# A change to a kernel

A Trainium2 kernel in raw Bass. Each change is traced through the code before it is run; then its result is given, and at the end why.

## The inputs

From the reference program:

~~~python
kernel_name = 'mk_early_fusion_d1_tok_img768_r4_188ae3'
~~~

The reference program's inputs, by name, type and shape:

~~~text
x: float32 [8, 3, 112, 112]
txt: float32 [8, 128, 192]
L0_tok_W: float32 [768, 192]
L0_tok_b: float32 [192]
L0_tok_positions: float32 [1, 192, 14, 14]
L0_tok_cls_embedding: float32 [1, 1, 192]
L0_attn_e: float32 [2, 512, 192]
L0_attn_p: float32 [2, 512, 192]
L0_attn_ln_w: float32 [192]
L0_attn_W_qk: float32 [12, 192]
L0_attn_W_o: float32 [192, 2304]
L0_attn_wte: float32 [50257, 192]
L0_ffn_gate_w: float32 [192, 16]
L0_ffn_gate_b: float32 [16]
L0_ffn_bias: float32 [16]
L0_ffn_Wu: float32 [16, 192, 128]
L0_ffn_bu: float32 [16, 128]
L0_ffn_Wg: float32 [16, 192, 128]
L0_ffn_bg: float32 [16, 128]
L0_ffn_Wd: float32 [16, 128, 192]
L0_ffn_bd: float32 [16, 192]
L0_ffn_sWu: float32 [192, 128]
L0_ffn_sbu: float32 [128]
L0_ffn_sWg: float32 [192, 128]
L0_ffn_sbg: float32 [128]
L0_ffn_sWd: float32 [128, 192]
L0_ffn_sbd: float32 [192]
~~~

## The kernel

This version passes the check below. Parts that the changes do not touch are left out, as marked.

~~~python
from contextlib import ExitStack
import numpy as np
import concourse.bass as bass
from concourse import mybir
F32 = mybir.dt.float32
F32R = mybir.dt.float32r
BF16 = mybir.dt.bfloat16
ALU = mybir.AluOpType
ACT = mybir.ActivationFunctionType
AX = mybir.AxisListType
P = 128
EPS = 1e-5
MASKED = -1e30
NEVER = -3e38
class Tally:
    def __init__(self, sem):
        self.sem, self.base, self.n = sem, 0, 0
    @property
    def at(self):
        return self.base + self.n
    def mark(self, ins):
        ins.then_inc(self.sem, 1)
        self.n += 1
    def restart(self, base):
        self.base, self.n = base, 0
def early_fusion_kernel(nc, x, txt, tok_W, tok_b, tok_pos, tok_cls, ln_w, W_qk, W_o, wte,
                        gate_w, gate_b, bias, Wu, bu, Wg, bg, Wd, bd, sWu, sbu, sWg, sbg, sWd, sbd, out):
    PAIRS, _, KX, _ = x.shape
    B = 2 * PAIRS
    NTXT, _, E = txt.shape
    NPOS = 49
    NIMG = 1 + NPOS
    S = NIMG + NTXT
    TAIL = S - P
    NH = W_qk.shape[1] // 2
    EB = E - P
    V = wte.shape[0]
    NE = Wu.shape[0]
    HID = Wu.shape[2]
    GRP = 4
    UPB = NH // GRP
    UPP = 2 * UPB
    SP = P + 64
    CW = 2 * S
    TT = 2 * TAIL
    COLS = [(0, P), (CW - P, P), (P, TT)]
    NCH = NH * E // P
    SCALE = float(E) ** -0.5
    WARM = 16
    WROWS = V // P
    WR = 14
    NCHUNK = WROWS // WR
    WREST = V - P * WROWS
    assert TAIL <= 64 and EB == 64 and HID == P and WROWS == WR * NCHUNK and NH == GRP * UPB
    assert PAIRS == 4 and KX == 6 and NPOS <= 64
    NT = 3 * PAIRS
    TG = NE // 2
    TOPK = 4
    ROUTE = 2.5
    NW = NE + 1
    with ExitStack() as ctx:
        def sb(name, shape, dt=F32):
            return ctx.enter_context(nc.sbuf_tensor(name, shape, dt))
        def sem(name):
            return ctx.enter_context(nc.semaphore(name))
        bank = [ctx.enter_context(nc.psum_tensor(f"bank{n}", [P, 512], F32)) for n in range(8)]
# ... lines 67 to 77 left out
        upper = sb("upper", [P, 1])
        sign = sb("sign", [P, 1])
        wtok = sb("wtok", [P, KX, E])
        postab = sb("postab", [P, E])
        tokb = sb("tokb", [P, E])
        area_a = sb("area_a", [P, 2 * NH * SP])
        area_b = sb("area_b", [P, 2 * NH * SP])
        def part_of(area, at, *shape):
            n = 1
            for d in shape[1:]:
                n *= d
            names = "abcd"[:len(shape) - 1]
            dims = {c: d for c, d in zip(names, shape[1:])}
            return area[0:shape[0], at:at + n].rearrange(f"p ({' '.join(names)}) -> p {' '.join(names)}", **dims)
        woT = sb("woT", [P, NCH, E])
        w2 = sb("w2", [P, 2, NH])
        w2a, w2b = w2[:, 0], w2[0:64, 1]
        lnw = sb("lnw", [P, E])
        gwa = sb("gwa", [P, NE])
# ... lines 97 to 102 left out
        R = sb("R", [P, NT, E])
        z = sb("z", [P, 2, 2, E])
        st = sb("st", [P, 4, 6])
        mv = sb("mv", [P, 4, 2])
        pause = sb("pause", [P, 1])
        ve = sb("ve", [P, 4])
        rs = sb("rs", [P, 4])
        xn = sb("xn", [P, 2, 2, E])
        xa = sb("xa", [P, 2, SP])
        xb = sb("xb", [P, 2, SP])
        qa = part_of(area_a, 0, P, 2, 3, NH, 64)
        qb = part_of(area_b, 0, P, 2, 3, NH, 64)
        nmax = sb("nmax", [P, 2, 6])
        psums = sb("psums", [P, 2, 6])
        rsum = sb("rsum", [P, 6])
        pm = sb("pm", [P, 2, GRP, P])
        pt = sb("pt", [P, 2, 2, S])
        pT0 = sb("pT0", [P, GRP, S])
        pT1 = sb("pT1", [P, GRP, TAIL])
        oT = sb("oT", [P, NCH, CW])
        ximg = oT[:].rearrange("p c t -> p (c t)")[:, 0:PAIRS * KX * P].rearrange("p (i k t) -> p i k t", i=PAIRS, k=KX)
# ... lines 124 to 126 left out
        cbc = sb("cbc", [P, E])
        fa = part_of(area_a, 0, P, PAIRS, CW)
        fb = part_of(area_a, PAIRS * CW, P, PAIRS, CW)
        xf = hin[:].rearrange("p b c e -> p (b c e)").rearrange("p (i t e) -> p i t e", i=PAIRS, t=3)
        lg = sb("lg", [P, NT, NE])
# ... lines 132 to 139 left out
        PAD = 8
# ... lines 141 to 152 left out
        with nc.sbuf_tensor("wacc", [P, 2, WR, E], F32) as wacc:
# ... lines 154 to 174 left out
        s_w2 = sem("s_w2")
        s_pad = sem("s_pad")
        var_ready = sem("var_ready")
        rstd_ready = sem("rstd_ready")
        z_ready = sem("z_ready")
        xn_ready = sem("xn_ready")
        xnT_psum = sem("xnT_psum")
        xnT_ready = sem("xnT_ready")
        qa_ready = sem("qa_ready")
        qb_ready = sem("qb_ready")
        scores_main = sem("scores_main")
        scores_tail = sem("scores_tail")
        max_main = sem("max_main")
        max_tail = sem("max_tail")
        exp_main = sem("exp_main")
        exp_tail = sem("exp_tail")
        prob_main = sem("prob_main")
# ... lines 192 to 237 left out
        WLOADS = 6
        DLOADS = 3
        block = ctx.enter_context(nc.Block())
        @block.sync
        def _(sp):
            TM = P - NIMG
            def text_in(n, b0, b1):
                sp.dma_start(hin[NIMG:P, b0:b1, 0, :], txt[0:TM, b0:b1, :]).then_inc(s_text[n], 16)
                sp.dma_start(hin[0:TAIL, b0:b1, 1, :], txt[TM:NTXT, b0:b1, :]).then_inc(s_text[n], 16)
# ... lines 247 to 264 left out
            def load_in(slot, up, gt):
                for c, w in enumerate((up, gt)):
                    sp.dma_start(wra[:, slot, c, :], w[0:P, :]).then_inc(w_in[slot], 16)
                    sp.dma_start(wrb[0:64, slot, c, :], w[P:E, :]).then_inc(w_in[slot], 16)
                    sp.dma_start(wrb[64:P, slot, c, :], w[P:E, :]).then_inc(w_in[slot], 16)
            def load_down(slot, dn, b1, b2):
                sp.dma_start(wdn[:, slot, :], dn).then_inc(wd_in[slot], 16)
                sp.dma_start(bcol[:, slot, 0:1], b1).then_inc(wd_in[slot], 16)
                sp.dma_start(bcol[:, slot, 1:2], b2).then_inc(wd_in[slot], 16)
            def routed_in(slot, e):
                load_in(slot, Wu[bass.ds(e, 1)].rearrange("a k h -> (a k) h"),
                        Wg[bass.ds(e, 1)].rearrange("a k h -> (a k) h"))
            def routed_down(slot, e):
                load_down(slot, Wd[bass.ds(e, 1)].rearrange("a k h -> (a k) h"),
                          bu[bass.ds(e, 1)].rearrange("a h -> h a"), bg[bass.ds(e, 1)].rearrange("a h -> h a"))
            def split_done(k):
                sp.wait_ge(wal_ready, k + 1)
                sp.wait_ge(wbs_ready, k + 1)
# ... lines 283 to 306 left out
        def _(pool):
# ... lines 308 to 349 left out
            own.mark(pool.tensor_copy(nregf[:], nregi[:]))
            pool.wait_ge(pool_own, own.at)
            own.mark(pool.tensor_tensor(nregf[:], nregf[:], shift[:], ALU.add))
            pool.wait_ge(pool_own, own.at)
            pool.memset(wts[:], 1.0).then_inc(s_const, 1)
            pool.wait_ge(s_const, 1)
            pool.memset(qb[64:P], 0.0).then_inc(s_pad, 1)
            pool.wait_ge(s_pad, 3)
            def rstd(n, count):
                pool.wait_ge(var_ready, count)
                pool.tensor_tensor(rs[:, 0:n], ve[:, 0:n], mhalf[:, 0:n], ALU.pow).then_inc(rstd_ready, 1)
            def add_rows(c):
                side = c % 2
                if c >= 2:
                    pool.wait_ge(wte_in[side], 16 * (c // 2))
                    pool.dma_start(wacc[:, side], wte_v[c], accum_op=ALU.add,
                                   max_dma_last_dim=4 * WR * E // 2).then_inc(wte_in[side], 16)
                else:
                    pool.dma_start(wacc[:, side], wte_v[c]).then_inc(wte_in[side], 16)
# ... lines 369 to 386 left out
            def x_lows(i):
                pool.wait_ge(xfT_act, 2 * i + 2)
                pool.tensor_tensor(xal[:, i], fa[:, i], xah[:, i].bitcast(F32), ALU.subtract).then_inc(x_low, 1)
                pool.wait_ge(xfT_dve, 2 * i + 2)
                pool.tensor_tensor(xbl[:, i], fb[:, i], xbh[:, i].bitcast(F32), ALU.subtract).then_inc(x_low, 1)
            for i in range(PAIRS - 1):
                rstd(3, PAIRS + i + 1)
            x_lows(0)
            x_lows(1)
            def w_low(slot, k):
                pool.wait_ge(wh_ready, 2 * k + 1)
                pool.tensor_tensor(wal[:, slot], wra[:, slot], wah[:, slot].bitcast(F32),
                                   ALU.subtract).then_inc(wal_ready, 1)
            w_low(0, 0)
            rstd(3, 2 * PAIRS)
            x_lows(2)
            x_lows(3)
            w_low(1, 1)
            with pool.Fori(0, NE // 2 - 1) as j:
                w_low(0, 2 * j + 2)
                w_low(1, 2 * j + 3)
            w_low(0, NE)
        @block.scalar
        def _(act):
            act.dma_start(wtok[:], tok_W).then_inc(s_tokw, 16)
            act.dma_start(w2[:], W_qk.rearrange("p (c h) -> p c h", c=2)).then_inc(s_small, 16)
            act.dma_start(postab[:], tok_pos).then_inc(s_pos, 16)
            act.dma_start(tokb[:], tok_b.rearrange("(a e) -> a e", a=1).broadcast_to([P, E])).then_inc(s_pos, 16)
            act.dma_start(lnw[:], ln_w.rearrange("(a e) -> a e", a=1).broadcast_to([P, E])).then_inc(s_small, 16)
            def turn_out(b, bt):
                act.wait_ge(xnT_psum, bt + 1)
                act.activation(xa[:, b, :], bank[7][:, 0:SP], ACT.Copy).then_inc(xnT_ready, 1)
                act.activation(xb[0:64, b, :], bank[7][0:64, SP:2 * SP], ACT.Copy).then_inc(xnT_ready, 1)
            def exps(u, U):
                sl = u % 2
                act.wait_ge(max_main, U + 1)
                for j in range(GRP):
                    last = act.activation(pm[:, sl, j, :], bank[0][:, j * P:(j + 1) * P], ACT.Exp,
                                          bias=nmax[:, sl, j:j + 1], accum_out=psums[:, sl, j:j + 1])
                last.then_inc(exp_main, 1)
                act.wait_ge(max_tail, U + 1)
                for k in range(2):
                    last = act.activation(pt[:, sl, k, :], bank[1][:, k * S:(k + 1) * S], ACT.Exp,
                                          bias=nmax[:, sl, 4 + k:5 + k], accum_out=psums[:, sl, 4 + k:5 + k])
                last.then_inc(exp_tail, 1)
            def prob_out(u, U):
                act.wait_ge(turned_main, U + 1)
                at = 0 if u < UPB else TAIL
                act.activation(pT0[:, :, at:at + P], bank[2][:, :].rearrange("p (j t) -> p j t", j=GRP),
                               ACT.Copy).then_inc(probT_main, 1)
            def mix_out(u, U):
                g, b = u % UPB, u // UPB
                act.wait_ge(pv_done, 3 * U + 1)
                act.activation(oT[:, 6 * g:6 * g + 2, b * S:(b + 1) * S],
                               bank[4][:, 0:2 * S].rearrange("p (j t) -> p j t", j=2), ACT.Copy).then_inc(ot_act, 1)
            def queries_b(b, bt, groups):
                for g in groups:
                    for h in range(GRP * g, GRP * g + GRP):
                        last = act.activation(qb[0:64, b, :, h, :], xb[0:64, b, :].rearrange("p (c t) -> p c t", c=3),
                                              ACT.Copy, scale=w2b[:, h:h + 1])
                    last.then_inc(qb_ready, 1)
            turn_out(0, 0)
            act.wait_ge(xnT_ready, 2)
            act.wait_ge(s_w2, 1)
            queries_b(0, 0, [0])
            turn_out(1, 1)
            queries_b(0, 0, [1])
            exps(0, 0)
            queries_b(0, 0, [2])
            act.wait_ge(xnT_ready, 4)
            queries_b(1, 1, range(UPB))
            def pair(i, last):
                U = UPP * i
                for u in range(UPP - 1):
                    exps(u + 1, U + u + 1)
                    if u >= 1:
                        mix_out(u - 1, U + u - 1)
                    if u == 3 and not last:
                        turn_out(0, 2 * i + 2)
                    prob_out(u, U + u)
                    if u == 4 and not last:
                        act.wait_ge(xnT_ready, 4 * i + 6)
                        queries_b(0, 2 * i + 2, [0, 1])
                mix_out(4, U + 4)
                if not last:
                    turn_out(1, 2 * i + 3)
                prob_out(5, U + 5)
                if not last:
                    exps(0, U + 6)
                mix_out(5, U + 5)
                if not last:
                    act.wait_ge(xnT_ready, 4 * i + 8)
                    queries_b(0, 2 * i + 2, [2])
                    queries_b(1, 2 * i + 3, range(UPB))
            with act.Fori(0, PAIRS - 1) as i:
                pair(i, False)
            pair(PAIRS - 1, True)
            act.wait_ge(avg_psum, 1)
            def features_act(i):
                act.wait_ge(xfT_psum, i + 1)
                act.activation(fa[:, i, :], bank[i % 2][:, 0:CW], ACT.Copy).then_inc(xfT_act, 1)
                act.activation(xah[:, i, :], bank[i % 2][:, 0:CW], ACT.Copy).then_inc(xfT_act, 1)
            def silu(st_, n):
                sl = n % 2
                act.wait_ge(up_ready, st_ + 1)
                if n >= 2:
                    act.wait_ge(hid_ready, st_ - 1)
                act.activation(sil[:, sl, :], bank[sl][:, 0:CW], ACT.Silu,
                               bias=bcol[:, (n // PAIRS) % 2, 0:1]).then_inc(silu_ready, 1)
            features_act(0)
            features_act(1)
            act.wait_ge(w_in[0], 16 * WLOADS)
            act.activation(wah[:, 0], wra[:, 0], ACT.Copy).then_inc(wh_ready, 1)
            act.activation(wbt[:], wrb[:, 0], ACT.Copy, scale=sign[:, 0:1]).then_inc(wh_ready, 1)
            features_act(2)
            act.wait_ge(wd_in[0], 16 * DLOADS)
# ... lines 503 to 506 left out
            def w_high(slot, loads):
                act.wait_ge(w_in[slot], 16 * WLOADS * loads)
                act.activation(wah[:, slot], wra[:, slot], ACT.Copy).then_inc(wh_ready, 1)
                act.activation(wbt[:], wrb[:, slot], ACT.Copy, scale=sign[:, 0:1]).then_inc(wh_ready, 1)
            for n in range(1, PAIRS):
                if n == 2:
                    w_high(1, 1)
                silu(n, n)
            def two_silus(j, last):
                for m in range(2 * PAIRS):
                    if m == 2:
                        w_high(0, j + 2)
                    if m == PAIRS + 2 and not last:
                        w_high(1, j + 2)
                    if m == 0:
                        act.wait_ge(wd_in[1], 16 * DLOADS * (j + 1))
                    if m == PAIRS:
                        act.wait_ge(wd_in[0], 16 * DLOADS * (j + 2))
                    silu(2 * PAIRS * j + PAIRS + m, PAIRS + m)
# ... lines 526 to 528 left out
            for q in range(NT // 4):
                act.wait_ge(wT_psum, q + 1)
                act.activation(wT[:, 4 * q:4 * q + 4, :], wT_bank[q][0:NW, :].rearrange("p (t r) -> p t r", t=4),
                               ACT.Copy).then_inc(wT_ready, 1)
            for i in range(PAIRS):
                act.wait_ge(bias_added, (3 * i + 2) // 2 + 1)
# ... lines 535 to 539 left out
        def _(pe):
            pe.wait_ge(s_const, 1)
            for _ in range(WARM):
                pe.matmul(bank[0][:, :], identb[:], cmask[:].rearrange("p (a t) -> p a t", a=1).broadcast_to([P, GRP, P]),
                          start=True, stop=True)
            def embed(i):
                pe.wait_ge(s_x[i], 16)
                for k in range(KX):
                    last = pe.matmul(emb_bank[i][:, 0:E], ximg[:, i, k, :], wtok[:, k, :], start=(k == 0), stop=(k == KX - 1))
                last.then_inc(s_embps, 1)
            pe.wait_ge(s_tokw, 16)
            embed(0)
            embed(1)
            def turn_in(b, bt, i):
                pe.wait_ge(z_ready, 2 * i + b + 1)
                if not isinstance(bt, int) or bt:
                    pe.wait_ge(xnT_ready, 2 * bt)
                pe.transpose(bank[7][:, 0:P], z[:, b, 0, 0:P], ident[:])
                pe.transpose(bank[7][:, P:SP], z[0:64, b, 1, 0:P], ident[0:64, 0:64])
                pe.transpose(bank[7][0:64, SP:SP + P], z[:, b, 0, P:E], ident[:])
                pe.transpose(bank[7][0:64, SP + P:2 * SP], z[0:64, b, 1, P:E], ident[0:64, 0:64]).then_inc(xnT_psum, 1)
            def scores(u, U):
                g, b = u % UPB, u // UPB
                h = GRP * g
                main = bank[0][:, :].rearrange("p (j t) -> p j t", j=GRP)
                if not isinstance(U, int) or U:
                    pe.wait_ge(exp_main, U)
                split = bank[0][:, :].rearrange("p (j c t) -> p j c t", j=GRP, c=2)
                pe.matmul(split, xa[:, b, 0:P], qa[:, b, 0:2, h:h + GRP, :].rearrange("p c j t -> p j c t"),
                          start=True, stop=False)
                pe.matmul(split, xb[:, b, 0:P], qb[:, b, 0:2, h:h + GRP, :].rearrange("p c j t -> p j c t"),
                          start=False, stop=False)
                pe.matmul(main, identb[:], cmask[:].rearrange("p (a t) -> p a t", a=1).broadcast_to([P, GRP, P]),
                          start=False, stop=True).then_inc(scores_main, 1)
                if not isinstance(U, int) or U:
                    pe.wait_ge(exp_tail, U)
                for k in range(2):
                    o = bank[1][:, k * S:(k + 1) * S]
                    pair_a = qa[:, b, 2, h + 2 * k:h + 2 * k + 2, :].rearrange("p j t -> p (j t)")
                    pair_b = qb[:, b, 2, h + 2 * k:h + 2 * k + 2, :].rearrange("p j t -> p (j t)")
                    pe.matmul(o, pair_a, xa[:, b, 0:S], start=(k == 0), stop=False, skip_group_check=True)
                    pe.matmul(o, pair_b, xb[:, b, 0:S], start=False, stop=(k == 1), skip_group_check=True)
                o = bank[1][:, 0:2 * S].rearrange("p (j t) -> p j t", j=2)[:, :, P:S]
                pe.matmul(o, identb[:], tmask[:, 0:TAIL].rearrange("p (a t) -> p a t", a=1).broadcast_to([P, 2, TAIL]),
                          start=False, stop=True, skip_group_check=True).then_inc(scores_tail, 1)
            def queries_in(bt, g):
                pe.wait_ge(qa_ready, UPB * bt + g + 1)
                pe.wait_ge(qb_ready, UPB * bt + g + 1)
            def turn_probs(u, U):
                sl = u % 2
                pe.wait_ge(prob_main, U + 1)
                for j in range(GRP):
                    last = pe.transpose(bank[2][:, j * P:(j + 1) * P], pm[:, sl, j, :], ident[:])
                last.then_inc(turned_main, 1)
                pe.wait_ge(prob_tail, U + 1)
                for k in range(2):
                    pe.transpose(bank[3][:, k * P:(k + 1) * P], pt[:, sl, k, 0:P], ident[:])
                    last = pe.transpose(bank[3][0:TAIL, (2 + k) * P:(3 + k) * P], pt[:, sl, k, P:S], ident[:])
                last.then_inc(turned_tail, 1)
            def mix(u, U, i):
                b = u // UPB
                tl = slice(P, S) if b == 0 else slice(0, TAIL)
                pe.wait_ge(probT_main, U + 1)
# ... lines 603 to 608 left out
                for q in range(2):
# ... lines 610 to 616 left out
                    pe.matmul(o[:, :, tl], xn[:, b, 1, 0:P], pT1[:, 2 * q:2 * q + 2, :], start=False,
                              stop=True, skip_group_check=True).then_inc(pv_done, 1)
                halves = [bank[6][64 * jj:64 * jj + 64, 0:2 * S].rearrange("p (q t) -> p q t", q=2) for jj in range(2)]
                for jj, o in enumerate(halves):
# ... lines 621 to 625 left out
            def turn_ffn(i):
                pe.wait_ge(xf_ready, i + 1)
                if i >= 2:
                    pe.wait_ge(xfT_act, 2 * (i - 1))
                    pe.wait_ge(xfT_dve, 2 * (i - 1))
                for t, (at, n) in enumerate(COLS):
                    pe.transpose(bank[i % 2][:, at:at + n], xf[0:n, i, t, 0:P], ident[0:n, 0:n])
                    last = pe.transpose(bank[2 + i % 2][:, at:at + n], xf[0:n, i, t, P:2 * P], ident[0:n, 0:n])
                last.then_inc(xfT_psum, 1)
            def gate(i):
                pe.wait_ge(xfT_act, 2 * i + 1)
                pe.wait_ge(xfT_dve, 2 * i + 1)
                if i >= 1:
                    pe.wait_ge(gate_ready, i)
                for t, (at, n) in enumerate(COLS):
                    o = bank[6][0:n, t * NE:(t + 1) * NE]
                    pe.matmul(o, fa[:, i, at:at + n], gwa[:], start=True, stop=False)
                    last = pe.matmul(o, fb[0:64, i, at:at + n], gwb[:], start=False, stop=True)
                last.then_inc(gate_psum, 1)
            def project(U, between=()):
                pe.wait_ge(ot_act, U + UPP)
                pe.wait_ge(ot_dve, 2 * (U + UPB))
                for t, (at, n) in enumerate(COLS):
                    if t == 1:
# ... lines 650 to 653 left out
                    if t >= 1:
                        last.then_inc(wo_done, 1)
                    for step, k in between[t] if between else ():
                        step(k)
            turn_in(0, 0, 0)
            turn_in(1, 1, 0)
            pe.wait_ge(s_pad, 3)
            queries_in(0, 0)
            scores(0, 0)
            embed(2)
            embed(3)
            def mean():
                pe.wait_ge(wsum_ready, 1)
                pe.wait_ge(wte_rest, 16)
                pe.wait_ge(xnT_ready, 2 * B)
                parts = [wacc[:, 0, r, :] for r in range(4)] + [wrest[:]]
                for o, at, m in ((bank[7][:, 0:1], 0, P), (bank[7][0:64, 1:2], P, 64), (bank[7][64:P, 1:2], P, 64)):
                    for k, part in enumerate(parts):
                        last = pe.matmul(o, part[:, at:at + m], vmean[:], start=(k == 0), stop=(k == len(parts) - 1))
                last.then_inc(avg_psum, 1)
            def mean_projected():
                pe.wait_ge(avg_ready, 1)
                pe.wait_ge(wbar_ready, 1)
                for c in range(3):
                    last = pe.matmul(bank[7][:, E:2 * E], avg[:, c // 2:c // 2 + 1].broadcast_to([P, P]), wbar[:, c, :],
                                     start=(c == 0), stop=(c == 2))
                last.then_inc(c_psum, 1)
            def pair(i, last):
                U = UPP * i
                for u in range(UPP - 1):
                    queries_in(2 * i + (u + 1) // UPB, (u + 1) % UPB)
                    scores(u + 1, U + u + 1)
                    if u >= 1:
                        mix(u - 1, U + u - 1, i)
                    if u == 3 and not last:
                        turn_in(0, 2 * i + 2, i + 1)
                    if u == 4 and last:
                        mean()
                    turn_probs(u, U + u)
                mix(4, U + 4, i)
                if last:
                    mean_projected()
                if not last:
                    turn_in(1, 2 * i + 3, i + 1)
                turn_probs(5, U + 5)
                if not last:
                    queries_in(2 * i + 2, 0)
                    scores(0, U + 6)
                mix(5, U + 5, i)
                if last:
                    pe.wait_ge(s_small2, 96)
                    project(U, (((turn_ffn, 0),), ((turn_ffn, 1), (gate, 0), (turn_ffn, 2)), ((gate, 1),)))
                else:
                    project(U)
# ... lines 708 to 712 left out
            def products(dst, c, i, k):
                o = dst[:, 0:CW]
                pe.matmul(o, wah[:, k, c], xah[:, i], start=True, stop=False)
                pe.matmul(o, wah[:, k, c], xal[:, i], start=False, stop=False)
                pe.matmul(o, wal[:, k, c], xah[:, i], start=False, stop=False)
                pe.matmul(o, wbs[:, k, c], xbh[:, i], start=False, stop=False)
                return pe.matmul(o, wbs[:, k, c], xbl[:, i], start=False, stop=True)
            def expert_in(k, loads, slot):
                pe.wait_ge(w_in[slot], 16 * WLOADS * loads)
                pe.wait_ge(wd_in[slot], 16 * DLOADS * loads)
                pe.wait_ge(wh_ready, 2 * k + 2)
                pe.wait_ge(wal_ready, k + 1)
                pe.wait_ge(wbs_ready, k + 1)
            def up_gate(n, st_, k):
                sl = n % 2
                if n >= 2:
                    pe.wait_ge(silu_ready, st_ - 1)
                products(bank[sl], 0, n % PAIRS, k).then_inc(up_ready, 1)
                if n >= 2:
                    pe.wait_ge(hid_ready, st_ - 1)
                products(bank[2 + sl], 1, n % PAIRS, k).then_inc(gt_ready, 1)
            def down(n, st_, k):
                sl = n % 2
                pe.wait_ge(hid_ready, st_ + 1)
                for t, (at, rows) in enumerate(COLS):
                    if n >= 2 and t != 1:
                        pe.wait_ge(acc_done, 2 * (st_ - 1) - (1 if t == 0 else 0))
                    o = bank[4 + sl][:, t * E:(t + 1) * E] if t < 2 else bank[6 + sl][0:TT, 0:E]
                    last = pe.matmul(o, hidT[:, sl, at:at + rows], wdn[:, k, :], start=True, stop=True)
                    if t >= 1:
                        last.then_inc(down_done, 1)
# ... lines 744 to 782 left out
            for r in range(NT // 2):
                pe.wait_ge(wT_ready, min(NT // 4, max(r, 1)))
                for t in (2 * r, 2 * r + 1):
                    last = pe.matmul(bias_bank[r][:, (t % 2) * E:(t % 2 + 1) * E], wT[:, t, :], bdx[:], start=True,
                                     stop=True)
                last.then_inc(bias_psum, 1)
        @block.vector
        def _(dve):
            own = Tally(dve_own)
            def link(ins):
                own.mark(ins)
                dve.wait_ge(dve_own, own.at)
            dve.memset(hin[:, :, 1, :], 0.0).then_inc(s_zero, 1)
            own.mark(dve.memset(lg[:], 0.0))
            own.mark(dve.memset(scan[:], 0.0))
            own.mark(dve.memset(mv[:], 1.0))
            dve.memset(xb[64:P], 0.0).then_inc(s_pad, 1)
            dve.memset(pT1[:], 0.0).then_inc(s_pad, 1)
            own.mark(dve.memset(R[:, 2::3, :], 0.0))
            dve.wait_ge(s_const, 1)
            own.mark(dve.reciprocal(nreg[:], nregf[:]))
            dve.wait_ge(dve_own, own.at)
            own.mark(dve.tensor_scalar(nnreg[:], nreg[:], -1.0, None, ALU.mult))
            dve.wait_ge(s_small, 32)
            dve.scalar_tensor_tensor(out=w2[:], in0=w2[:], scalar=SCALE, in1=w2[:], op0=ALU.mult,
                                     op1=ALU.mult).then_inc(s_w2, 1)
            dve.wait_ge(s_w2, 1)
            link(dve.tensor_scalar(lnw[:], lnw[:], (1.0 + EPS) ** -0.5, None, ALU.mult))
            dve.wait_ge(s_pos, 32)
            link(dve.tensor_tensor(postab[:], postab[:], tokb[:], ALU.add))
            def embeds_out(i):
                dve.wait_ge(s_embps, i + 1)
                for half in range(2):
                    rows = slice(64 * half, 64 * half + NPOS)
                    last = dve.tensor_tensor(hin[0:NPOS, 2 * i + half, 0, :], emb_bank[i][rows, 0:E], postab[rows, :], ALU.add)
                last.then_inc(s_hin, 1)
            def stats_begin(tiles, add):
                n = len(tiles)
                for t, src in enumerate(tiles):
                    own.mark(dve.bn_stats(st[0:src.shape[0], t, :], src))
                dve.wait_ge(dve_own, own.at)
                dve.memset(pause[:], 0.0)
                for t, src in enumerate(tiles):
                    own.mark(dve.bn_aggr(mv[0:src.shape[0], t, :], st[0:src.shape[0], t, :]))
                dve.wait_ge(dve_own, own.at)
                dve.tensor_scalar(ve[:, 0:n], mv[:, 0:n, 1], add, None, ALU.add).then_inc(var_ready, 1)
            def norm_begin(h):
                stats_begin([h[:, 0, 0, :], h[:, 0, 1, :], h[:, 1, 0, :], h[:, 1, 1, :]], EPS * EPS / (1.0 + EPS))
            def norm_end(i, h):
                dve.wait_ge(rstd_ready, i + 1)
                for b in range(2):
                    for t in range(2):
                        own.mark(dve.tensor_scalar(z[:, b, t, :], h[:, b, t, :], mv[:, 2 * b + t, 0:1],
                                                   rs[:, 2 * b + t:2 * b + t + 1], ALU.subtract, ALU.mult))
                    dve.wait_ge(dve_own, own.at)
                    dve.tensor_tensor(z[:, b], z[:, b], lnw[:].rearrange("p (a e) -> p a e", a=1)
                                      .broadcast_to([P, 2, E]), ALU.mult).then_inc(z_ready, 1)
            def keep(b, i):
                dve.wait_ge(z_ready, 2 * i + b + 1)
                dve.tensor_copy(xn[:, b], z[:, b]).then_inc(xn_ready, 1)
            def queries(b, bt, groups=range(UPB)):
                dve.wait_ge(xnT_ready, 2 * bt + 2)
                for h in range(GRP * groups[0], GRP * (groups[-1] + 1)):
                    last = dve.tensor_scalar(qa[:, b, :, h, :], xa[:, b, :].rearrange("p (c t) -> p c t", c=3),
                                             w2a[:, h:h + 1], None, ALU.mult)
                    if h % GRP == GRP - 1:
                        last.then_inc(qa_ready, 1)
            def maxima(u, U):
                sl = u % 2
                dve.wait_ge(scores_main, U + 1)
                dve.tensor_reduce(nmax[:, sl, 0:GRP], bank[0][:, :].rearrange("p (j t) -> p j t", j=GRP), AX.X,
                                  ALU.max, negate=True).then_inc(max_main, 1)
                dve.wait_ge(scores_tail, U + 1)
                dve.tensor_reduce(nmax[:, sl, GRP:GRP + 2], bank[1][:, 0:2 * S].rearrange("p (j t) -> p j t", j=2),
                                  AX.X, ALU.max, negate=True).then_inc(max_tail, 1)
            def divide(u, U):
                sl = u % 2
                dve.wait_ge(exp_main, U + 1)
                dve.wait_ge(exp_tail, U + 1)
                link(dve.reciprocal(rsum[:], psums[:, sl, :]))
                dve.tensor_tensor(pm[:, sl], pm[:, sl],
                                  rsum[:, 0:GRP].rearrange("p (j a) -> p j a", a=1).broadcast_to([P, GRP, P]),
                                  ALU.mult).then_inc(prob_main, 1)
                dve.tensor_tensor(pt[:, sl], pt[:, sl],
                                  rsum[:, GRP:GRP + 2].rearrange("p (j a) -> p j a", a=1).broadcast_to([P, 2, S]),
                                  ALU.mult).then_inc(prob_tail, 1)
            def tails_out(u, U):
                at = P if u < UPB else 0
                dve.wait_ge(turned_tail, U + 1)
                dve.tensor_copy(pT0[:, :, at:at + TAIL], bank[3][:, 0:2 * P].rearrange("p (j t) -> p j t", j=GRP)
                                [:, :, 0:TAIL]).then_inc(probT_tail, 1)
                dve.tensor_copy(pT1[0:TAIL, :, :], bank[3][0:TAIL, 2 * P:4 * P].rearrange("p (j t) -> p j t", j=GRP)
                                [:, :, 0:TAIL]).then_inc(probT_tail, 1)
            def mix_out(u, U):
                g, b = u % UPB, u // UPB
                dve.wait_ge(pv_done, 3 * U + 2)
                dve.tensor_copy(oT[:, 6 * g + 3:6 * g + 5, b * S:(b + 1) * S],
                                bank[5][:, 0:2 * S].rearrange("p (j t) -> p j t", j=2)).then_inc(ot_dve, 1)
                dve.wait_ge(pv_done, 3 * U + 3)
                dve.tensor_copy(oT[:, 6 * g + 2:6 * g + 6:3, b * S:(b + 1) * S],
                                bank[6][:, 0:2 * S].rearrange("p (q t) -> p q t", q=2)).then_inc(ot_dve, 1)
            def residual(i):
                for t in range(3):
                    dve.wait_ge(wo_done, 2 * i + (1 if t < 2 else 2))
                    n, m = COLS[t][1], t // 2
                    src = bank[4][:, t * E:(t + 1) * E] if t < 2 else bank[5][0:n, 0:E]
                    old = hin[:, 2 * i + t, 0, :] if t < 2 else htail[0:n, i, :]
                    dve.scalar_tensor_tensor(out=R[0:n, 3 * i + t, :], in0=src, scalar=nreg[0:n, m:m + 1], in1=old,
                                             op0=ALU.mult, op1=ALU.add).then_inc(proj_read, 1)
            def logits(i):
                dve.wait_ge(gate_psum, i + 1)
                dve.tensor_tensor(lg[:, 3 * i:3 * i + 2, :], bank[6][:, 0:2 * NE].rearrange("p (t e) -> p t e", t=2),
                                  gbb[:].rearrange("p (a e) -> p a e", a=1).broadcast_to([P, 2, NE]), ALU.add)
                dve.tensor_tensor(lg[0:TT, 3 * i + 2, :], bank[6][0:TT, 2 * NE:3 * NE], gbb[0:TT, :],
                                  ALU.add).then_inc(gate_ready, 1)
            def tiles_of(i):
                return [R[0:COLS[t][1], 3 * i + t, :] for t in range(3)]
            def correct(i):
                dve.wait_ge(proj_read, 3 * (PAIRS if i == PAIRS - 1 else PAIRS - 1))
                tiles = tiles_of(i)
                for t in range(3):
                    n, m = COLS[t][1], t // 2
                    own.mark(dve.scalar_tensor_tensor(out=tiles[t], in0=cbc[0:n, :], scalar=nnreg[0:n, m:m + 1],
                                                      in1=tiles[t], op0=ALU.mult, op1=ALU.add))
                dve.wait_ge(dve_own, own.at)
                stats_begin(tiles, EPS)
            def experts_in(i):
                dve.wait_ge(rstd_ready, PAIRS + i + 1)
                tiles = tiles_of(i)
                for t in range(3):
                    n = COLS[t][1]
                    dve.tensor_scalar(xf[0:n, i, t, 0:E], tiles[t], mv[0:n, t, 0:1], rs[0:n, t:t + 1],
                                      ALU.subtract, ALU.mult)
                    last = dve.tensor_scalar(xf[0:n, i, t, E:2 * P], tiles[t][:, P:E], mv[0:n, t, 0:1],
                                             rs[0:n, t:t + 1], ALU.subtract, ALU.mult)
                last.then_inc(xf_ready, 1)
            def w_stack(slot, k):
                dve.wait_ge(wh_ready, 2 * k + 2)
                dve.scalar_tensor_tensor(out=wbs[:, slot], in0=wrb[:, slot], scalar=upper[:, 0:1],
                                         in1=wbt[:].bitcast(F32), op0=ALU.mult, op1=ALU.add).then_inc(wbs_ready, 1)
            def fuse(n, st_):
                sl = n % 2
                dve.wait_ge(gt_ready, st_ + 1)
                dve.wait_ge(silu_ready, st_ + 1)
                if n >= 2:
                    dve.wait_ge(down_done, 2 * (st_ - 1))
                dve.scalar_tensor_tensor(out=hidT[:, sl, 0:CW], in0=bank[2 + sl][:, 0:CW],
                                         scalar=bcol[:, (n // PAIRS) % 2, 1:2], in1=sil[:, sl, :], op0=ALU.add,
                                         op1=ALU.mult).then_inc(hid_ready, 1)
            def features_out(i):
                dve.wait_ge(xfT_psum, i + 1)
                dve.tensor_copy(fb[:, i, :], bank[2 + i % 2][:, 0:CW]).then_inc(xfT_dve, 1)
                dve.tensor_copy(xbh[:, i, :], bank[2 + i % 2][:, 0:CW]).then_inc(xfT_dve, 1)
            embeds_out(0)
            dve.wait_ge(s_text[0], 48)
            dve.wait_ge(s_hin, 1)
            norm_begin(hin[:, 0:2])
            embeds_out(1)
            norm_end(0, hin[:, 0:2])
            queries(0, 0)
            keep(0, 0)
            keep(1, 0)
            dve.wait_ge(s_text[1], 64)
            dve.wait_ge(s_hin, 2)
            norm_begin(hin[:, 2:4])
            maxima(0, 0)
            embeds_out(2)
            embeds_out(3)
            queries(1, 1)
            def pair(i, last, norms):
                U = UPP * i
                for u in range(UPP - 1):
                    divide(u, U + u)
                    maxima(u + 1, U + u + 1)
                    if u >= 1:
                        mix_out(u - 1, U + u - 1)
# ... lines 959 to 977 left out
                            dve.tensor_copy(avg[:], bank[7][:, 0:2]).then_inc(avg_ready, 1)
                    if not last:
                        if u == 1:
                            norm_end(i + 1, hin[:, 2 * i + 2:2 * i + 4] if isinstance(i, int) else hin[:, bass.ds(2 * i + 2, 2)])
                        if u == 3:
                            keep(0, i + 1)
                            queries(0, 2 * i + 2, [0])
                        if u == 4:
                            queries(0, 2 * i + 2, [1, 2])
                divide(5, U + 5)
                mix_out(4, U + 4)
                tails_out(5, U + 5)
                if last:
                    dve.wait_ge(c_psum, 1)
                    link(dve.tensor_copy(cbc[:], bank[7][:, E:2 * E]))
                    correct(0)
                if not last:
                    maxima(0, U + 6)
                mix_out(5, U + 5)
                if not last:
                    keep(1, i + 1)
                    queries(1, 2 * i + 3)
                    if norms:
                        norm_begin(hin[:, bass.ds(2 * i + 4, 2)])
                else:
                    experts_in(0)
                    correct(1)
                    experts_in(1)
                    features_out(0)
# ... lines 1007 to 1014 left out
            per = UPP + (4 + 4) + 4
            with dve.Fori(0, PAIRS - 2) as i:
                own.restart(per * i + start)
                pair(i, False, True)
# ... lines 1019 to 1030 left out
            def rows(v, n):
                return v.rearrange("p (t a) -> p t a", a=1).broadcast_to([P, NT, n])
            def softmax_start():
                dve.wait_ge(gate_ready, PAIRS)
                link(dve.tensor_reduce(mx[:], lg[:], AX.X, ALU.max))
                dve.tensor_tensor(lg[:], lg[:], rows(mx[:], NE), ALU.subtract).then_inc(nmx_ready, 1)
            def softmax_end():
                dve.wait_ge(gexp, 1)
                link(dve.tensor_reduce(mx[:], sc[:], AX.X, ALU.add))
                link(dve.reciprocal(mx[:], mx[:]))
                link(dve.tensor_tensor(sc[:], sc[:], rows(mx[:], NE), ALU.mult))
                link(dve.tensor_tensor(sel[:], sc[:],
                                       rbias[:].rearrange("p (a e) -> p a e", a=1).broadcast_to([P, NT, NE]), ALU.add))
                link(dve.tensor_reduce(gs[:], sel[:].rearrange("p t (g a) -> p t g a", a=2), AX.X, ALU.add))
# ... lines 1045 to 1065 left out
            def choose_groups():
                first_four(gs, TG)
                pairs = above[:, :, 0:TG].rearrange("p t (g a) -> p t g a", a=1).broadcast_to([P, NT, TG, 2])
                link(dve.tensor_tensor(sel[:].rearrange("p t (g a) -> p t g a", a=2),
                                       sel[:].rearrange("p t (g a) -> p t g a", a=2), pairs, ALU.mult))
                link(dve.tensor_scalar(gs[:], above[:, :, 0:TG], -1.0, -NEVER, ALU.add, ALU.mult))
                pairs = gs[:].rearrange("p t (g a) -> p t g a", a=1).broadcast_to([P, NT, TG, 2])
                link(dve.tensor_tensor(sel[:].rearrange("p t (g a) -> p t g a", a=2),
                                       sel[:].rearrange("p t (g a) -> p t g a", a=2), pairs, ALU.add))
            def choose_experts():
                first_four(sel, NE)
                dve.scalar_tensor_tensor(out=wts[:, :, 0:NE], in0=above[:], scalar=ROUTE, in1=sc[:], op0=ALU.mult,
                                         op1=ALU.mult).then_inc(wts_ready, 1)
            def gather(n, st_, e):
                sl, i = n % 2, n % PAIRS
# ... lines 1081 to 1130 left out
_INS = ['x', 'txt', 'L0_tok_W', 'L0_tok_b', 'L0_tok_positions', 'L0_tok_cls_embedding', 'L0_attn_ln_w', 'L0_attn_W_qk',
# ... lines 1132 to 1134 left out
_OUTS = [((8, 178, 192), 'float32')]
def _patches(x):
    b, c, h, w = x.shape
    g = h // 16
    t = x.reshape(b, c, g, 16, g, 16).transpose(0, 2, 4, 1, 3, 5).reshape(b // 2, 2, g * g, c * 2, P)
    out = np.zeros((b // 2, P, c * 2, 2, 64), x.dtype)
    out[..., 0:g * g] = t.transpose(0, 4, 3, 1, 2)
    return out.reshape(b // 2, P, c * 2, P)
def _positions(pos):
    e, h = pos.shape[1:3]
    t = pos[0, :, 0::2, 0::2].reshape(e, -1).T
    out = np.zeros((2, 64, e), pos.dtype)
    out[:, 0:t.shape[0]] = t
    return out.reshape(P, e)
def _head_scales(w):
    out = np.zeros((P, 2, w.shape[0]), w.dtype)
    out[:, 0] = w[:, 0:P].T
    out[0:64, 1] = w[:, P:].T
    return out.reshape(P, -1)
def _head_rows(w):
    e = w.shape[0]
    t = w.T.reshape(-1, 2, e, e)
    low = t[:, :, P:].reshape(-1, 1, P, e)
    return np.concatenate([t[:, :, 0:P], low], axis=1).reshape(-1, P, e).transpose(1, 0, 2)
_LAID = {'x': _patches, 'txt': lambda t: t.transpose(1, 0, 2), 'L0_tok_W': lambda w: w.reshape(-1, P, w.shape[1]).transpose(1, 0, 2),
         'L0_tok_positions': _positions, 'L0_attn_W_qk': _head_scales, 'L0_attn_W_o': _head_rows}
def kernel(**inputs):
# ... lines 1162 to 1167 left out
    for name in _INS:
        a = _np.ascontiguousarray(_LAID[name](_np.asarray(inputs[name])) if name in _LAID else inputs[name])
        arrays[f"in_{name}_dram"] = a
        args.append(nc.dram_tensor(f"in_{name}_dram", a.shape, _mybir.dt.from_np(a.dtype), kind="ExternalInput").ap())
    for i, (shape, dtype) in enumerate(_OUTS):
        dt = _mybir.dt.from_np(_np.dtype(dtype))
        args.append(nc.dram_tensor(f"out_{i}_dram", shape, dt, kind="ExternalOutput").ap())
# ... lines 1175 to 1178 left out
~~~

## The check

Each version is built for the chip and then run in the instruction-level simulator with its race detector on. The run must end, and the outputs must be finite and agree with the reference within bounds. A version can fail by a data race, a semaphore race, a deadlock, NaN or inf, wrong values, a read of memory that it has not written, or a refusal by the build. The simulator fills memory that was never written with NaN and refuses most reads of bytes that still belong to an earlier tile. The race detector takes semaphore waits and drains, with what follows from them, as order. Queue order serves between TensorE's matmuls and transposes, except in the row-tile case below; on another engine it does not order a compute instruction's write after an earlier compute instruction's read, whatever the distance. It also counts as data races, when nothing orders them, two engines on one PSUM bank and 32-partition quadrant, reads included; two matmuls from different row tiles of one tiling mode into one bank and quadrant; and two Pool instructions in which different Q7 cores both read or both write the same 16 partitions, the cores being counted from each operand's start partition. A wait on an engine's compute instruction covers its earlier compute instructions. Most reads of SBUF or PSUM bytes last written under another tensor's name are refused, padding included.

## Change 1, to the kernel above

~~~diff
--- before.py
+++ after.py
@@ -81,7 +81,9 @@
         postab = sb("postab", [P, E])
         tokb = sb("tokb", [P, E])
         area_a = sb("area_a", [P, 2 * NH * SP])
-        area_b = sb("area_b", [P, 2 * NH * SP])
+        with nc.sbuf_tensor("area_b", [P, 2 * NH * SP], F32) as area_b:
+            pass
+        round_b = sb("round_b", [P, 2 * NH * SP], F32R)
         def part_of(area, at, *shape):
             n = 1
             for d in shape[1:]:
@@ -109,9 +111,11 @@
         rs = sb("rs", [P, 4])
         xn = sb("xn", [P, 2, 2, E])
         xa = sb("xa", [P, 2, SP])
-        xb = sb("xb", [P, 2, SP])
+        xb = sb("xb", [64, 2, SP])
+        xbu = sb("xbu", [P, 2, SP], F32R)
+        xbv = sb("xbv", [P, 2, SP], F32R)
         qa = part_of(area_a, 0, P, 2, 3, NH, 64)
-        qb = part_of(area_b, 0, P, 2, 3, NH, 64)
+        qb = part_of(round_b, 0, P, 2, 3, NH, 64)
         nmax = sb("nmax", [P, 2, 6])
         psums = sb("psums", [P, 2, 6])
         rsum = sb("rsum", [P, 6])
@@ -181,7 +185,9 @@
         xnT_psum = sem("xnT_psum")
         xnT_ready = sem("xnT_ready")
         qa_ready = sem("qa_ready")
+        qb_high = sem("qb_high")
         qb_ready = sem("qb_ready")
+        xb_low = sem("xb_low")
         scores_main = sem("scores_main")
         scores_tail = sem("scores_tail")
         max_main = sem("max_main")
@@ -353,8 +359,6 @@
             pool.wait_ge(pool_own, own.at)
             pool.memset(wts[:], 1.0).then_inc(s_const, 1)
             pool.wait_ge(s_const, 1)
-            pool.memset(qb[64:P], 0.0).then_inc(s_pad, 1)
-            pool.wait_ge(s_pad, 3)
             def rstd(n, count):
                 pool.wait_ge(var_ready, count)
                 pool.tensor_tensor(rs[:, 0:n], ve[:, 0:n], mhalf[:, 0:n], ALU.pow).then_inc(rstd_ready, 1)
@@ -416,6 +420,8 @@
             def turn_out(b, bt):
                 act.wait_ge(xnT_psum, bt + 1)
                 act.activation(xa[:, b, :], bank[7][:, 0:SP], ACT.Copy).then_inc(xnT_ready, 1)
+                act.activation(xbu[0:64, b, :], bank[7][0:64, SP:2 * SP], ACT.Copy)
+                act.activation(xbu[64:P, b, :], bank[7][0:64, SP:2 * SP], ACT.Copy)
                 act.activation(xb[0:64, b, :], bank[7][0:64, SP:2 * SP], ACT.Copy).then_inc(xnT_ready, 1)
             def exps(u, U):
                 sl = u % 2
@@ -444,7 +450,7 @@
                     for h in range(GRP * g, GRP * g + GRP):
                         last = act.activation(qb[0:64, b, :, h, :], xb[0:64, b, :].rearrange("p (c t) -> p c t", c=3),
                                               ACT.Copy, scale=w2b[:, h:h + 1])
-                    last.then_inc(qb_ready, 1)
+                    last.then_inc(qb_high, 1)
             turn_out(0, 0)
             act.wait_ge(xnT_ready, 2)
             act.wait_ge(s_w2, 1)
@@ -464,9 +470,11 @@
                     if u == 3 and not last:
                         turn_out(0, 2 * i + 2)
                     prob_out(u, U + u)
+                    if u == 3 and not last:
+                        act.wait_ge(xnT_ready, 4 * i + 6)
+                        queries_b(0, 2 * i + 2, [0])
                     if u == 4 and not last:
-                        act.wait_ge(xnT_ready, 4 * i + 6)
-                        queries_b(0, 2 * i + 2, [0, 1])
+                        queries_b(0, 2 * i + 2, [1])
                 mix_out(4, U + 4)
                 if not last:
                     turn_out(1, 2 * i + 3)
@@ -567,8 +575,9 @@
                 split = bank[0][:, :].rearrange("p (j c t) -> p j c t", j=GRP, c=2)
                 pe.matmul(split, xa[:, b, 0:P], qa[:, b, 0:2, h:h + GRP, :].rearrange("p c j t -> p j c t"),
                           start=True, stop=False)
-                pe.matmul(split, xb[:, b, 0:P], qb[:, b, 0:2, h:h + GRP, :].rearrange("p c j t -> p j c t"),
-                          start=False, stop=False)
+                for x_ in (xbu, xbv):
+                    pe.matmul(split, x_[:, b, 0:P], qb[:, b, 0:2, h:h + GRP, :].rearrange("p c j t -> p j c t"),
+                              start=False, stop=False)
                 pe.matmul(main, identb[:], cmask[:].rearrange("p (a t) -> p a t", a=1).broadcast_to([P, GRP, P]),
                           start=False, stop=True).then_inc(scores_main, 1)
                 if not isinstance(U, int) or U:
@@ -578,13 +587,16 @@
                     pair_a = qa[:, b, 2, h + 2 * k:h + 2 * k + 2, :].rearrange("p j t -> p (j t)")
                     pair_b = qb[:, b, 2, h + 2 * k:h + 2 * k + 2, :].rearrange("p j t -> p (j t)")
                     pe.matmul(o, pair_a, xa[:, b, 0:S], start=(k == 0), stop=False, skip_group_check=True)
-                    pe.matmul(o, pair_b, xb[:, b, 0:S], start=False, stop=(k == 1), skip_group_check=True)
+                    pe.matmul(o, pair_b, xbu[:, b, 0:S], start=False, stop=False, skip_group_check=True)
+                    pe.matmul(o, pair_b, xbv[:, b, 0:S], start=False, stop=(k == 1), skip_group_check=True)
                 o = bank[1][:, 0:2 * S].rearrange("p (j t) -> p j t", j=2)[:, :, P:S]
                 pe.matmul(o, identb[:], tmask[:, 0:TAIL].rearrange("p (a t) -> p a t", a=1).broadcast_to([P, 2, TAIL]),
                           start=False, stop=True, skip_group_check=True).then_inc(scores_tail, 1)
             def queries_in(bt, g):
                 pe.wait_ge(qa_ready, UPB * bt + g + 1)
                 pe.wait_ge(qb_ready, UPB * bt + g + 1)
+                if g == 0:
+                    pe.wait_ge(xb_low, bt + 1)
             def turn_probs(u, U):
                 sl = u % 2
                 pe.wait_ge(prob_main, U + 1)
@@ -657,7 +669,7 @@
                         step(k)
             turn_in(0, 0, 0)
             turn_in(1, 1, 0)
-            pe.wait_ge(s_pad, 3)
+            pe.wait_ge(s_pad, 1)
             queries_in(0, 0)
             scores(0, 0)
             embed(2)
@@ -796,7 +808,6 @@
             own.mark(dve.memset(lg[:], 0.0))
             own.mark(dve.memset(scan[:], 0.0))
             own.mark(dve.memset(mv[:], 1.0))
-            dve.memset(xb[64:P], 0.0).then_inc(s_pad, 1)
             dve.memset(pT1[:], 0.0).then_inc(s_pad, 1)
             own.mark(dve.memset(R[:, 2::3, :], 0.0))
             dve.wait_ge(s_const, 1)
@@ -847,6 +858,21 @@
                                              w2a[:, h:h + 1], None, ALU.mult)
                     if h % GRP == GRP - 1:
                         last.then_inc(qa_ready, 1)
+            def split_low(b, bt):
+                dve.wait_ge(xnT_ready, 2 * bt + 2)
+                for at in (0, 64):
+                    last = dve.tensor_tensor(xbv[at:at + 64, b, :], xb[:, b, :], xbu[0:64, b, :].bitcast(F32),
+                                             ALU.subtract)
+                last.then_inc(xb_low, 1)
+            def query_lows(b, bt, groups):
+                dve.wait_ge(xnT_ready, 2 * bt + 2)
+                for g in groups:
+                    dve.wait_ge(qb_high, UPB * bt + g + 1)
+                    for h in range(GRP * g, GRP * g + GRP):
+                        last = dve.scalar_tensor_tensor(out=qb[64:P, b, :, h, :], in0=xb[0:64, b, :].rearrange(
+                            "p (c t) -> p c t", c=3), scalar=w2b[:, h:h + 1], in1=qb[0:64, b, :, h, :].bitcast(F32),
+                            op0=ALU.mult, op1=ALU.subtract)
+                    last.then_inc(qb_ready, 1)
             def maxima(u, U):
                 sl = u % 2
                 dve.wait_ge(scores_main, U + 1)
@@ -939,16 +965,23 @@
             norm_begin(hin[:, 0:2])
             embeds_out(1)
             norm_end(0, hin[:, 0:2])
-            queries(0, 0)
+            split_low(0, 0)
+            queries(0, 0, [0])
+            query_lows(0, 0, [0])
+            queries(0, 0, [1, 2])
             keep(0, 0)
             keep(1, 0)
+            split_low(1, 1)
+            query_lows(0, 0, [1])
             dve.wait_ge(s_text[1], 64)
             dve.wait_ge(s_hin, 2)
             norm_begin(hin[:, 2:4])
             maxima(0, 0)
             embeds_out(2)
             embeds_out(3)
+            query_lows(0, 0, [2])
             queries(1, 1)
+            query_lows(1, 1, range(UPB))
             def pair(i, last, norms):
                 U = UPP * i
                 for u in range(UPP - 1):
@@ -981,8 +1014,10 @@
                             norm_end(i + 1, hin[:, 2 * i + 2:2 * i + 4] if isinstance(i, int) else hin[:, bass.ds(2 * i + 2, 2)])
                         if u == 3:
                             keep(0, i + 1)
+                            split_low(0, 2 * i + 2)
                             queries(0, 2 * i + 2, [0])
                         if u == 4:
+                            query_lows(0, 2 * i + 2, [0])
                             queries(0, 2 * i + 2, [1, 2])
                 divide(5, U + 5)
                 mix_out(4, U + 4)
@@ -995,8 +1030,12 @@
                     maxima(0, U + 6)
                 mix_out(5, U + 5)
                 if not last:
+                    query_lows(0, 2 * i + 2, [1])
                     keep(1, i + 1)
+                    split_low(1, 2 * i + 3)
+                    query_lows(0, 2 * i + 2, [2])
                     queries(1, 2 * i + 3)
+                    query_lows(1, 2 * i + 3, range(UPB))
                     if norms:
                         norm_begin(hin[:, bass.ds(2 * i + 4, 2)])
                 else:
~~~

### Trace

**Step 1. The diff, hunk by hunk.**
- `area_b` is opened and closed at once. `round_b` (F32R, same size) follows.
- `xb` shrinks to 64 partitions. `xbu` and `xbv` are new F32R `[P, 2, SP]` buffers, and `qb` views `round_b`.
- Semaphores `qb_high` and `xb_low` are new.
- Pool loses the `qb[64:P]` memset and its `s_pad` 3 wait.
- `turn_out` writes `xbu` twice from bank 7 before `xb`.
- `queries_b` marks `qb_high`. Group 0 moves to u == 3.
- `scores` uses `xbu` and `xbv` against `qb`, in banks 0 and 1. `queries_in` adds `xb_low`. PE waits `s_pad` 1.
- Vector loses the `xb[64:P]` memset and gains `split_low` and `query_lows` at the start and in `pair`.

**Step 2. Storage.** With E = 192 and EB = 64, NH is 12, SP 192, S 178. `area_b` is 2·12·192·4 = 18432 bytes and `round_b` is the same, so after the early close both names cover one range. `qb` needs 2·3·12·64 = 4608 elements, exactly the buffer. `xb` reserves the same bytes as before. The two new buffers add 2·1536 = 3072 bytes per partition, and the full total cannot be formed because allocations are left out. Could a later `area_b` view read bytes last written as `round_b`? Those views are in left-out lines. No printed line shows such a read.

**Step 3. Arithmetic.** `xbu` holds rounded x in both halves, and `xbv` holds `xb - xbu[0:64]` in both halves. `qb[0:64]` is rounded w·x, and `qb[64:P]` is w·x minus that. The `xbu` product gives xh·qh + xh·ql, and `xbv` gives xl·qh + xl·ql. Their sum is the former 64-row product, up to the rounding of small residuals. In bank 1, only k = 0 has `start=True`; k = 1 finds its columns' bits clear and overwrites, then adds. The Trainium skill's PSUM page states this per-column rule. The extra matmuls keep `start=False`.

**Step 4. Operands.** Each new matmul has F32R on both sides: `xbu`/`xbv` with `qb`. The moving pattern `[128,4,2,64]` matches `split`; the tail is 128 by 178, within one bank. `split_low` reads partitions 0–63 twice and writes at 0 or 64. `query_lows` reads `xb`, `w2b` and `qb`, all from partition 0, and writes at 64. The Trainium skill's VectorE page ties its hang to two SBUF inputs in different quadrants; here they start in the same one. `scalar_tensor_tensor` sees `[64,3,64]` on all three tensors.

**Step 5. First writes.** PE used to need zeros in `xb[64:P]` and `qb[64:P]`. Now PE reads `xbu` (Scalar, both halves), `xbv` (Vector, both halves) and `qb` (Scalar low rows, Vector high rows). Bank 7 columns SP..2·SP are filled by two transposes of 128 and 64 columns, so no column is unwritten.

`s_pad` now has one printed increment, for `pT1`, and PE waits for 1. The removed Pool wait followed the removed memset. The next Pool `rstd` waits on `var_ready`, issued by Vector after its memsets. No other printed line waits on `s_pad`.

**Step 6. Start-up by hand.** Scalar `turn_out(0,0)` takes `xnT_ready` to 2, and the second increment follows both `xbu` writes on that engine. `queries_b` group 0 gives `qb_high` 1. Vector: `split_low` waits 2 and gives `xb_low` 1; `queries` gives `qa_ready` 1; `query_lows` waits `qb_high` 1 and gives `qb_ready` 1. PE `queries_in(0,0)` needs 1, 1, 1.

Vector `split_low(1,1)` needs `xnT_ready` 4. Scalar's `turn_out(1,1)` precedes `exps(0,0)`, and PE's `turn_in(1,1,0)` needs only `z_ready` 2 and `xnT_ready` 2. `qb_high` 2 also comes before `exps(0,0)`. `maxima(0,0)` then runs. `qb_high` 3 follows `exps(0,0)`, whose maxima are issued ahead of `query_lows(0,0,[2])`. No cycle forms; `qb_high` 4 to 6 follow.

**Step 7. A middle trip, i = 1, U = 6.** At Scalar u == 3, `exps(4)`, `mix_out(2)`, `turn_out(0,4)` and `prob_out(3)` precede group 0. `prob_out(3)` needs PE's `turn_probs(3)`, which needs Vector's `divide(3)`, at the head of Vector's u == 3. `split_low(0,4)` waits `xnT_ready` 10, the same value the next `queries` awaits. At Vector u == 4, `qb_high` 13 has been supplied by Scalar at u == 3, which depends on nothing from Vector's u == 4.

PE `queries_in(4,0)` needs `qb_ready` 13 and `xb_low` 5, both given before its `scores(0,12)`. After that Vector waits `qb_high` 14 (Scalar u == 4), `xnT_ready` 12, `qb_high` 15 and then 16 to 18. Scalar reaches 15 after `mix_out(5)`, which needs PE `mix(5)`, issued before any wait for `qb_ready` 14. The chain ends.

**Step 8. Overwrites for b = 0.** Does `turn_out(0, …)` overtake readers of `xb`/`xbu`? Scalar has passed `max_main` U+5, a Vector increment after `scores_main` U+5. PE scores 0–2 are therefore done, and Vector's `query_lows` reads for the old batch are earlier Vector instructions. `split_low(0)` writes `xbv[:,0]` after `maxima(4)` waited `scores_tail` U+5, past scores 2. `qb[64:P,0]` is rewritten at u == 4, also past scores 2. Those waits order all three.

**Step 9. Overwrites for b = 1.** `turn_out(1, …)` follows `exps(5)`, which waits `max_tail` U+6, hence `scores_tail` U+6: PE's last reads of `xbu[:,1]` and `qb[:,1]` are over. Vector's writes of `xbv[:,1]` and `qb[64:P,1]` follow `maxima(5)`. Vector's reads of the old `qb[0:64,1]` are covered by that same Vector increment before Scalar rewrites them.

**Step 10. Counts and last trip.** `qb_high` is raised by Scalar alone and `qb_ready` and `xb_low` by Vector alone, in order g0, g1, g2 and then the partner batch. `own` gets no new marks, so `per` still holds. The last pair has no new batch and all insertions in `pair` are under `not last`. For i = 2, the maxima are `qb_ready` 24 and `xb_low` 8, equal to PE's last needs.

**Step 11. Late reuse.** Later writes into `area_b` go through views that are in left-out lines. Whatever waits for the last scores also covers the new Vector accesses, since `qb_ready` precedes those scores.

**Step 12. Weighing.** No fault was found in printed lines. Space and hidden `area_b` views remain small risks. The riskiest new access is Vector's read of `qb[0:64]` while Scalar refills it, closed by `dve.wait_ge(qb_high, UPB * bt + g + 1)` and, for the overwrite, by `act.wait_ge(max_main, U + 1)`. The forecast is a pass.

Verdict before the run: it passes the check (chance of passing: 80 in 100).

### Result

The version passed the check. It also gave the right result on a Trainium2 chip.

## Why change 1 passed

A near version failed with a data race:

~~~text
PsumBankConflict: PSUM bank conflict (core 0): DVE READ(bank7) and the earlier Activation READ(bank7) both use PSUM bank 7, partitions 0-31, and nothing orders them: the earlier instruction is Activation instruction #9 and engine DVE is only synchronized with Activation instructions through #8.
Prior Instruction I-378 : ACT Activation out=[dt.float32@xb_set:[[384, 64], [1, 192]]] in=[dt.float32@bank7_set+192:[[512, 64], [1, 192]], 0, 1, 0] func=ActivationFunctionType.Copy  update:S[xnT_ready]++1
[cut]
~~~

From that version to this one:

~~~diff
--- before.py
+++ after.py
@@ -189,5 +189,4 @@
         qb_ready = sem("qb_ready")
         xb_low = sem("xb_low")
-        xb_high = sem("xb_high")
         scores_main = sem("scores_main")
         scores_tail = sem("scores_tail")
@@ -423,5 +422,5 @@
                 act.activation(xa[:, b, :], bank[7][:, 0:SP], ACT.Copy).then_inc(xnT_ready, 1)
                 act.activation(xbu[0:64, b, :], bank[7][0:64, SP:2 * SP], ACT.Copy)
-                act.activation(xbu[64:P, b, :], bank[7][0:64, SP:2 * SP], ACT.Copy).then_inc(xb_high, 1)
+                act.activation(xbu[64:P, b, :], bank[7][0:64, SP:2 * SP], ACT.Copy)
                 act.activation(xb[0:64, b, :], bank[7][0:64, SP:2 * SP], ACT.Copy).then_inc(xnT_ready, 1)
             def exps(u, U):
@@ -564,5 +563,4 @@
                 if not isinstance(bt, int) or bt:
                     pe.wait_ge(xnT_ready, 2 * bt)
-                    pe.wait_ge(xb_low, bt)
                 pe.transpose(bank[7][:, 0:P], z[:, b, 0, 0:P], ident[:])
                 pe.transpose(bank[7][:, P:SP], z[0:64, b, 1, 0:P], ident[0:64, 0:64])
@@ -862,7 +860,7 @@
                         last.then_inc(qa_ready, 1)
             def split_low(b, bt):
-                dve.wait_ge(xb_high, bt + 1)
+                dve.wait_ge(xnT_ready, 2 * bt + 2)
                 for at in (0, 64):
-                    last = dve.tensor_tensor(xbv[at:at + 64, b, :], bank[7][0:64, SP:2 * SP], xbu[0:64, b, :].bitcast(F32),
+                    last = dve.tensor_tensor(xbv[at:at + 64, b, :], xb[:, b, :], xbu[0:64, b, :].bitcast(F32),
                                              ALU.subtract)
                 last.then_inc(xb_low, 1)
~~~

The rule, which the check states, is that two engines on one PSUM bank and quadrant, reads included, race unless ordered. The Trainium skill's PSUM page says the same of the chip and reports wrong data from colliding reads.

The weak place is `split_low`, whose Vector instructions run close to `turn_out`. In the near version it read `bank[7][0:64, SP:2 * SP]` after `dve.wait_ge(xb_high, bt + 1)`. `xb_high` was raised by the `xbu[64:P]` copy, so the following copy into `xb` could still be reading bank 7. The message names that copy as I-378, Activation #9, with Vector synchronized only through #8.

Here the first input is `xb[:, b, :]` in SBUF, so Vector does not touch bank 7 in `split_low`. The wait `dve.wait_ge(xnT_ready, 2 * bt + 2)` is met by the increment on the `xb` copy, the last of the four. It therefore covers `xb` and, as the check says, both earlier `xbu` copies. For batch 0 the value is 2.

In `turn_in`, PE refills bank 7 only after `pe.wait_ge(xnT_ready, 2 * bt)`, which covers all four Scalar reads of the preceding fill.

The simulator pass and the right result on the chip are both given; the near version's effect on a chip is not run.

The trace in hindsight. Step 6 was nearest to deciding: it ties `split_low` to `xnT_ready` 2, whose second increment follows both `xbu` writes. No step, however, asked which engines read bank 7 together, and step 4 passed over `split_low`'s input being in SBUF rather than PSUM. Step 12 ranked `qb[0:64]` as the riskiest access instead. Recounted, the values in steps 7 and 10 hold: 13, 5, 10 and 12, then 24 and 8. The pass settles the space doubt and the hidden `area_b` views of step 2. Steps 2 and 11 leaned on left-out lines.

To carry over. When a second engine needs a value that another engine is copying out of a PSUM bank, check that its wait covers the last copy from that bank and quadrant, or that it reads the SBUF copy after a wait that covers that copy.
